# A change to a kernel

A Trainium2 kernel in Tile for eight cores. Each change is traced through the code before it is run; then its result is given, and at the end why.

## The inputs

From the reference program:

~~~python
kernel_name = 'mk_adj_resnorm_d2_adj_256_572df4'
def setup_float32(seed: int = 0):
    np.random.seed(seed)
    _w = jnp.asarray
    def _rec_inputs():
        import jax
        import jax.numpy as jnp
        _gk = jax.random.key(0)
        x = -0.0002928 + 1 * jax.random.normal(jax.random.fold_in(_gk, 1), (16, 1024, 256), jnp.float32)
        _a = jax.random.bernoulli(jax.random.fold_in(_gk, 2), 0.015625, (1024, 1024))
        _a = jnp.logical_or(_a, jnp.swapaxes(_a, -1, -2))
        _a = jnp.logical_or(_a, jnp.eye(1024, dtype=bool))
        _af = _a.astype(jnp.float32)
        _af = _af * jax.random.uniform(jax.random.fold_in(_gk, 3), (1024, 1024), jnp.float32, 0.05, 5.06092)
        adj = _af
        return x, adj
    x, adj = _rec_inputs()
    def _L0_gnn_setup():
        import jax, jax.numpy as jnp
        import numpy as np
        HEADS = 4
        key = jax.random.key(0)
        k1, k2, k3 = jax.random.split(key, 3)
        B, N, C = (16, 1024, 256)
        x = jax.random.normal(k1, (B, N, C), dtype=jnp.float32)
        para = jnp.ones((1, C, 32, 32), dtype=jnp.float32)
        adj = jax.random.normal(k2, (N, N), dtype=jnp.float32)
        kv_w = jax.random.normal(k3, (C, 2 * C), dtype=jnp.float32) * 0.02
        return {'x': x, 'para': para, 'adj': adj, 'kv_w': kv_w}
    _L0_gnn_all = _L0_gnn_setup()
    _L0_gnn_in = {k: v for k, v in _L0_gnn_all.items() if k in ('para', 'kv_w', )}
    del _L0_gnn_all
    def _L1_gnn_setup():
        import jax, jax.numpy as jnp
        import numpy as np
        N = 6890
        B = 32
        IN_DIM = 256
        HID_DIM = 128
        def _make_adj(key):
            a = jax.random.uniform(key, (N, N), dtype=jnp.float32)
            a = (a < 0.001).astype(jnp.float32)
            a = jnp.maximum(a, a.T)
            deg = jnp.sum(a, axis=1, keepdims=True)
            return a / jnp.maximum(deg, 1.0)
        def _graph_conv(x, adj, w_loop, w_neigh, b):
            loop = jnp.einsum('bnd,dh->bnh', x, w_loop)
            neigh = jnp.einsum('nm,bmh->bnh', adj, jnp.einsum('bnd,dh->bnh', x, w_neigh))
            return loop + neigh + b
        key = jax.random.key(0)
        k = jax.random.split(key, 8)
        s1 = 1.0 / np.sqrt(IN_DIM)
        s2 = 1.0 / np.sqrt(HID_DIM)
        return {'x': jax.random.normal(k[0], (B, N, IN_DIM), dtype=jnp.float32), 'adj': _make_adj(k[1]), 'w1_loop': jax.random.normal(k[2], (IN_DIM, HID_DIM), dtype=jnp.float32) * s1, 'w1_neigh': jax.random.normal(k[3], (IN_DIM, HID_DIM), dtype=jnp.float32) * s1, 'b1': jnp.zeros((HID_DIM,), dtype=jnp.float32), 'w2_loop': jax.random.normal(k[4], (HID_DIM, IN_DIM), dtype=jnp.float32) * s2, 'w2_neigh': jax.random.normal(k[5], (HID_DIM, IN_DIM), dtype=jnp.float32) * s2, 'b2': jnp.zeros((IN_DIM,), dtype=jnp.float32)}
    _L1_gnn_all = _L1_gnn_setup()
    _L1_gnn_in = {k: v for k, v in _L1_gnn_all.items() if k in ('w1_loop', 'w1_neigh', 'b1', 'w2_loop', 'w2_neigh', 'b2', )}
    del _L1_gnn_all
    return {
        "x": x,
        "adj": adj,
        "L0_gnn_para": _L0_gnn_in["para"],
        "L0_gnn_kv_w": _L0_gnn_in["kv_w"],
        "L1_gnn_w1_loop": _L1_gnn_in["w1_loop"],
        "L1_gnn_w1_neigh": _L1_gnn_in["w1_neigh"],
        "L1_gnn_b1": _L1_gnn_in["b1"],
        "L1_gnn_w2_loop": _L1_gnn_in["w2_loop"],
        "L1_gnn_w2_neigh": _L1_gnn_in["w2_neigh"],
        "L1_gnn_b2": _L1_gnn_in["b2"],
    }
def setup_inputs():
    return {k: jnp.asarray(v).astype(jnp.bfloat16) for k, v in setup_float32(0).items()}
~~~

## The kernel

This version passes the check below. Parts that the changes do not touch are left out, as marked.

~~~python
import concourse.bass as bass
import concourse.tile as tile
from concourse import mybir
from concourse.libnrt import (
    PhysicalAddress,
    get_dma_mask_from_physical,
    logical_to_physical_core_id,
)
from concourse.masks import make_identity
_N_CORES = 8
F32 = mybir.dt.float32
BF16 = mybir.dt.bfloat16
# ... lines 13 to 15 left out
NB = 2
N = 1024
C = 256
REC_LO = 1e-30
REC_HI = 1e26
def input_shard_spec():
    return {"x": (("core_a", "core_b", "hbm"), None, None)}
class Background:
    def __init__(self):
        self.gens = []
        self.ready = {}
        self.t = 0.0
        self.hold = None
    def push(self, gen, first=False):
        self.gens.insert(0 if first else len(self.gens), gen)
        self.ready[id(gen)] = self.t
    def _advance(self, gen):
        try:
# ... lines 34 to 44 stand in the diff
            gen = self.hold or next((g for g in self.gens if self.ready[id(g)] <= self.t), None)
            if gen is None:
                return
            self._advance(gen)
    def finish(self, gen):
        while gen in self.gens:
            ready = [g for g in self.gens if self.ready[id(g)] <= self.t]
            if self.hold:
                self._advance(self.hold)
            elif gen in ready:
                self._advance(gen)
            elif ready:
                self._advance(ready[0])
            else:
# ... lines 59 to 65 stand in the diff
                self._advance(gen)
def kernel(tc: tile.TileContext, ins: dict, outs: list) -> None:
    nc = tc.nc
    x, adj = ins["x"], ins["adj"]
    out = outs[0]
    kscale = (1.0 + 1e-06) / (8.0 + 1e-06)
    from contextlib import ExitStack
    with ExitStack() as ctx:
        const = ctx.enter_context(tc.sbuf_pool(name="const", bufs=1))
        keep = ctx.enter_context(tc.sbuf_pool(name="keep", bufs=1))
        psum = ctx.enter_context(tc.psum_pool(name="psum", bufs=3))
        ctx.enter_context(tc.manual_schedule(engines={mybir.EngineType.PE}))
        bg = Background()
        pid = nc.sync.partition_id()
        nc.scalar.preload_act_table(ACT.Exp)
        xT = [keep.tile([128, 2, N], BF16, name=f"xT{b}") for b in range(NB)]
        x_nat = [keep.tile([128, 8, C], BF16, name=f"xn{b}") for b in range(NB)]
        adj_n = keep.tile([128, 8, N], BF16, name="adj_n")
        adjT = keep.tile([128, 8, N], BF16, name="adjT")
        para = const.tile([128, 2, N], BF16, name="para")
        kvw = const.tile([128, 2, 2 * C], BF16, name="kvw")
        w1n = const.tile([128, 2, 128], BF16, name="w1n")
        w1l = const.tile([128, 2, 128], BF16, name="w1l")
        w2n = const.tile([128, C], BF16, name="w2n")
        w2l = const.tile([128, C], BF16, name="w2l")
        b1b = const.tile([128, 1], BF16, name="b1b")
        b1 = const.tile([128, 1], F32, name="b1")
        b2p = const.tile([128, C], BF16, name="b2p")
        ones = const.tile([128, 128], BF16, name="ones")
        ident = const.tile([128, 128], BF16, name="ident")
        mhalf = const.tile([128, 8], F32, name="mhalf")
# ... lines 97 to 101 left out
        nc.sync.dma_start(out=x_nat[0][:], in_=x[0].rearrange("(t p) c -> p t c", p=128))
# ... lines 103 to 106 left out
        nc.sync.dma_start(out=x_nat[1][:], in_=x[1].rearrange("(t p) c -> p t c", p=128))
        nc.vector.memset(ones[:], 1.0)
        nc.gpsimd.memset(mhalf[:], -0.5)
        make_identity(nc, ident[:])
        nc.sync.dma_start(out=w1n[:], in_=ins["L1_gnn_w1_neigh"][:, :].rearrange("(k p) m -> p k m", p=128))
# ... lines 112 to 114 left out
        nc.sync.dma_start(out=b1b[:], in_=ins["L1_gnn_b1"][:].unsqueeze(1))
# ... lines 116 to 119 left out
        c_bc = [keep.tile([128, 512 if b == 0 else N], F32, name=f"cbc{b}") for b in range(NB)]
# ... lines 121 to 124 left out
        recs = [keep.tile([128, 8, 4], F32, name=f"recs{b}") for b in range(NB)]
# ... lines 126 to 130 left out
        l1 = ctx.enter_context(tc.sbuf_pool(name="l1", bufs=1))
        stage = nc.dram_tensor("stage", [8, NB, N * C], BF16)
        def wtile(shape, dt=F32):
            return psum.tile(shape, dt, tag="w", name="w", bufs=2)
        def stile(shape):
            return psum.tile(shape, F32, tag="s", name="s")
        def evac(eng, out, in_):
            if eng == "a":
                nc.scalar.activation(out=out, in_=in_, func=ACT.Copy)
            else:
                nc.vector.tensor_copy(out=out, in_=in_)
        cps = {}
        def nb_part(b):
            w2 = wtile([128, 8])
            for t in range(8):
                for k in range(2):
                    nc.tensor.matmul(w2[:, t:t + 1], lhsT=xT[b][:, k, t * 128:(t + 1) * 128], rhs=ones[:, 0:1],
                                     start=(k == 0), stop=(k == 1))
            nc.vector.tensor_scalar(out=nbias[b][:], in0=w2[:], scalar1=-1.0 / 512.0, scalar2=None, op0=ALU.mult)
        def c_part(b, h, w):
            for k in range(2):
                nc.tensor.matmul(w, lhsT=ones[:], rhs=xT[b][:, k, h * 512:(h + 1) * 512], start=(k == 0), stop=(k == 1))
# ... lines 153 to 164 left out
        def v_part(b, t, w):
            for k in range(2):
                nc.tensor.matmul(w, lhsT=xT[b][:, k, t * 128:(t + 1) * 128], rhs=kvw[:, k, C:2 * C],
                                 start=(k == 0), stop=(k == 1))
        def v_evac(b, t0, t1_, w, eng):
            evac(eng, vA[b][:, t0:t1_, :, 0:64], w.rearrange("p t (h d) -> p t h d", h=4))
# ... lines 171 to 177 left out
        def vproj(b):
            for g in range(4):
                w = wtile([128, 2, C])
                for j in range(2):
                    v_part(b, g * 2 + j, w[:, j, :])
                v_evac(b, g * 2, g * 2 + 2, w[:], "v")
                yield "pe", 525
        wg = {}
        def wg_unit(b, h, u, sub_eng):
            th = ph.tile([128, 2, 512], F16, name="th", bufs=3)
            if h is None:
                nc.scalar.activation(out=th[:].rearrange("p a m -> p (a m)"), in_=c_bc[b][:], func=ACT.Tanh,
                                     bias=nbias[b][:, u:u + 1], scale=1.0 / 512.0)
                aj = adj_n[:, u, :].rearrange("p (a m) -> p a m", a=2)
            else:
                src = cps[b][:, 0:512] if h == 0 else c_bc[b][:]
                for j in range(2):
                    nc.scalar.activation(out=th[:, j, :], in_=src, func=ACT.Tanh,
                                         bias=nbias[b][:, 2 * u + j:2 * u + j + 1], scale=1.0 / 512.0)
# ... lines 197 to 235 left out
        flags = set()
        def after(f0, f1, gen):
            while f0 not in flags or f1 not in flags:
                yield "gap", 300
            yield from gen
        pre = {}
        Pt = {}
        sched = {"act": 0.0, "done": []}
        def act(ns):
            sched["act"] = max(sched["act"], bg.t) + ns
        def step(b, h, pr, mt):
            s = stile([128, 2, 512])
            for i in range(2):
                nc.tensor.matmul(s[:, i, :], lhsT=kT[b][i * 64:(i + 1) * 64, pr, mt * 128:(mt + 1) * 128],
                                 rhs=qT[b][i * 64:(i + 1) * 64, pr, h * 512:(h + 1) * 512], start=True, stop=True)
            p = pp.tile([128, 2, 512], BF16, name="p")
            nc.scalar.activation(out=p[:], in_=s[:], func=ACT.Exp, scale=float(kscale))
            Pt[b, h, pr, mt] = p
            if len(sched["done"]) >= 3:
                bg.t = max(bg.t, sched["done"][-3])
            bg.t += 263 if mt % 2 == 0 else 480
            sched["act"] = max(sched["act"], bg.t + 150) + 904
            sched["done"].append(sched["act"])
        def pre_tile(b, h):
            if (b, h) not in pre:
                pre[b, h] = l1.tile([128, 4, C], BF16, name="pre", bufs=2)
            return pre[b, h]
        def pv_norm(b, h, pr, i, w, j0, j1):
            rec = recs[b][:, (h * 2 + pr) * 2 + i, j0:j1]
            nc.vector.reciprocal(out=rec, in_=w[:, j0:j1, 64])
            c0 = pr * 128 + i * 64
            nc.vector.tensor_tensor(out=pre_tile(b, h)[:, j0:j1, c0:c0 + 64], in0=w[:, j0:j1, 0:64],
                                    in1=rec.unsqueeze(2).to_broadcast([128, j1 - j0, 64]), op=ALU.mult)
        def pv(b, h, pr):
            yield "gap", 1300
            ps = [Pt.pop((b, h, pr, mt)) for mt in range(8)]
            for i in range(2):
                w = wtile([128, 4, 65])
                for j in range(4):
                    for mt in range(8):
                        nc.tensor.matmul(w[:, j, :], lhsT=ps[mt][:, i, j * 128:(j + 1) * 128],
                                         rhs=vA[b][:, mt, pr * 2 + i, :], start=(mt == 0), stop=(mt == 7))
                    yield "hold", 290
                pv_norm(b, h, pr, i, w, 0, 4)
            flags.add(("pv", b, h, pr))
        def ln_stats(src, j0, j1, eps, mv, rs):
            n = j1 - j0
            st = l1.tile([128, 4, 6], F32, name="st", bufs=4)
            ve = l1.tile([128, 4], F32, name="ve", bufs=4)
            for j in range(n):
                nc.vector.bn_stats(out=st[:, j, :], in_=src[:, j, :])
            for j in range(n):
                nc.vector.bn_aggr(out=mv[:, j0 + j, :], in_=st[:, j, :])
            nc.vector.tensor_scalar(out=ve[:, 0:n], in0=mv[:, j0:j1, 1], scalar1=float(eps), scalar2=None, op0=ALU.add)
            nc.gpsimd.tensor_tensor(out=rs[:, j0:j1], in0=ve[:, 0:n], in1=mhalf[:, 0:n], op=ALU.pow)
        y3 = {}
        t1 = {}
        yT = {}
        hT = {}
        uT = {}
        def l1_tiles(b):
            if b not in yT:
                yT[b] = l1.tile([128, 2, N], BF16, name="yT", bufs=2)
                t1[b] = l1.tile([128, 8, 128], BF16, name="t1", bufs=2)
                hT[b] = l1.tile([128, N], BF16, name="h1T", bufs=2)
# ... lines 301 to 357 stand in the diff
            for mt in range(4):
                nc.tensor.matmul(w, lhsT=t1[b][:, mt, :], rhs=adjT[:, mt, h * 512:(h + 1) * 512],
                                 start=(mt == 0), stop=False)
                yield "hold", 263
            if h == 0:
                for k in range(2):
                    nc.tensor.matmul(w, lhsT=w1l[:, k, :], rhs=yT[b][:, k, 0:512], start=False, stop=False)
                yield "hold", 525
        def h1_b(b, h, w):
            if h == 1:
                for k in range(2):
                    nc.tensor.matmul(w, lhsT=w1l[:, k, :], rhs=yT[b][:, k, 512:1024], start=False, stop=False)
                yield "hold", 525
            for mt in range(4, 8):
                nc.tensor.matmul(w, lhsT=t1[b][:, mt, :], rhs=adjT[:, mt, h * 512:(h + 1) * 512],
                                 start=False, stop=(mt == 7))
                yield "hold", 263
        def h1_relu(b, h, w, eng):
            sl = slice(h * 512, (h + 1) * 512)
            if eng == "a":
                nc.scalar.activation(out=hT[b][:, sl], in_=w, func=ACT.Relu, bias=b1[:, 0:1])
# ... lines 379 to 395 stand in the diff
                yield "hold", 263
            evac(eng, uT[b][:, h * 512:(h + 1) * 512], w[:])
        def l1_mid(b):
            for h in range(2):
                w = wtile([128, 512])
                yield from h1_a(b, h, w[:])
                yield from h1_b(b, h, w[:])
                h1_relu(b, h, w[:], "v")
            yield "gap", 1300
            for h in range(2):
                yield from h1_tr(b, h, "v")
            yield "gap", 1300
            for h in range(2):
                yield from u_part(b, h, "v")
        zt = {}
        def z_pre(b, t, w):
            nc.tensor.matmul(w, lhsT=ones[:], rhs=b2p[:].unsqueeze(1).to_broadcast([128, 2, C]), start=True, stop=False)
            for j in range(2):
                nc.tensor.matmul(w[:, j, :], lhsT=hT[b][:, (t + j) * 128:(t + j + 1) * 128], rhs=w2l[:], start=False, stop=False)
        def l1_back(b, t, w, tail=False):
            for j in range(2):
                nc.tensor.matmul(w[:, j, :], lhsT=uT[b][:, (t + j) * 128:(t + j + 1) * 128], rhs=w2n[:], start=False,
                                 stop=(j == 1))
            r = l1.tile([128, 2, C], F32, name="r", bufs=3)
            nc.vector.scalar_tensor_tensor(out=r[:], in0=w, scalar=0.0, in1=y3[b, t // 4][:, t % 4:t % 4 + 2, :],
                                           op0=ALU.max, op1=ALU.add)
            mv = l1.tile([128, 2, 2], F32, name="mvb", bufs=4)
            rs = l1.tile([128, 2], F32, name="rsb", bufs=4)
            ln_stats(r[:], 0, 2, 4e-5, mv, rs)
            o = l1.tile([128, 2, C], BF16, name="o", bufs=4)
            if tail:
                nm = l1.tile([128, 2], F32, name="nm", bufs=4)
                nc.vector.scalar_tensor_tensor(out=nm[:], in0=mv[:, :, 0], scalar=-1.0, in1=rs[:], op0=ALU.mult, op1=ALU.mult)
            for j in range(2):
                if tail:
                    nc.scalar.activation(out=o[:, j, :], in_=r[:, j, :], func=ACT.Identity, scale=rs[:, j:j + 1],
                                         bias=nm[:, j:j + 1])
                else:
                    nc.vector.tensor_scalar(out=o[:, j, :], in0=r[:, j, :], scalar1=mv[:, j, 0:1], scalar2=rs[:, j:j + 1],
# ... lines 435 to 455 stand in the diff
            val = nc.values_load(ci[0:1, 0:1], engines=[ET.PE, ET.Activation, ET.DVE, ET.Pool, ET.SP])
            q_ = qT[b][:].rearrange("p a n -> p (a n)")
            k_ = kT[b][:].rearrange("p a n -> p (a n)")
            v_ = vA[b][:].rearrange("p t a d -> p t (a d)")
            p_ = p[:].rearrange("p t c -> p (t c)")
            with tc.If(val < 128 * 16):
                with tc.For_i(0, 8) as it:
                    j, pr = it // 2, it % 2
                    fq = l1.tile([128, 128], BF16, name="fq", bufs=1)
                    fk = l1.tile([128, N], BF16, name="fk", bufs=1)
                    fv = l1.tile([128, 8, 130], BF16, name="fv", bufs=1)
                    nc.vector.tensor_copy(out=fq[:], in_=q_[:, bass.ds(pr * N + j * 128 + h * 512, 128)])
                    nc.vector.tensor_copy(out=fk[:], in_=k_[:, bass.ds(pr * N, N)])
                    nc.vector.tensor_copy(out=fv[:], in_=v_[:, :, bass.ds(pr * 130, 130)])
                    for i in range(2):
                        s = stile([128, N])
                        for hh in range(2):
                            nc.tensor.matmul(s[:, hh * 512:(hh + 1) * 512],
                                             lhsT=fq[i * 64:(i + 1) * 64, :],
                                             rhs=fk[i * 64:(i + 1) * 64, hh * 512:(hh + 1) * 512],
                                             start=True, stop=True)
                        mx = l1.tile([128, 1], F32, name="fmx", bufs=1)
                        nc.vector.tensor_reduce(out=mx[:], in_=s[:], op=ALU.max, axis=mybir.AxisListType.X)
                        nc.vector.tensor_scalar(out=mx[:], in0=mx[:], scalar1=-float(kscale), scalar2=None, op0=ALU.mult)
                        scr = l1.tile([128, 2 * N], BF16, name="scr", bufs=1)
                        fe, ft = scr[:, 0:N], scr[:, N:2 * N].rearrange("p (t c) -> p t c", t=8)
                        den = l1.tile([128, 1], F32, name="fden", bufs=1)
                        nc.scalar.activation(out=fe, in_=s[:], func=ACT.Exp, scale=float(kscale), bias=mx[:, 0:1],
                                             accum_out=den[:])
                        nc.vector.reciprocal(out=den[:], in_=den[:])
                        wt = wtile([128, 8, 128], BF16)
                        for mt in range(8):
                            nc.tensor.transpose(wt[:, mt, :], fe[:, mt * 128:(mt + 1) * 128], ident[:])
                        nc.vector.tensor_copy(out=ft, in_=wt[:])
                        wo = wtile([128, 64])
                        for mt in range(8):
                            nc.tensor.matmul(wo[:], lhsT=ft[:, mt, :], rhs=fv[:, mt, i * 65:i * 65 + 64],
                                             start=(mt == 0), stop=(mt == 7))
                        nc.vector.tensor_scalar(out=p_[:, bass.ds(j * C + pr * 128 + i * 64, 64)], in0=wo[:],
                                                scalar1=den[:, 0:1], scalar2=None, op0=ALU.mult)
                nc.vector.tensor_tensor(out=p[:], in0=p[:], in1=x_nat[b][:, h * 4:(h + 1) * 4, :], op=ALU.add)
                ln_stats(p[:], 0, 4, 1e-5, mv, rs)
        def l1_rest(b):
            yield from l1_mid(b)
            for t in range(0, 8, 2):
                w = wtile([128, 2, C])
                z_pre(b, t, w[:])
                yield "hold", 525
                l1_back(b, t, w[:])
                yield "pe", 263
        cc = ctx.enter_context(tc.collective(replica_groups=[list(range(8))], shared_outs=[stage[:]], sems=8))
        state = {"entered": False, "n": 0}
        def send(b, t0, nt, o):
# ... lines 509 to 511 left out
            sv = stage[:, b, lo * C:hi * C]
            ov = out[:, :, :].rearrange("(r b) n c -> b r n c", b=2)[b]
            nc.sync.dma_start(out=ov[0, lo:hi].rearrange("(t p) c -> p t c", p=128), in_=o[:])
            for arm in tc.SwitchCoreId([mybir.EngineType.Pool], n=256):
# ... lines 516 to 524 left out
                        ps = logical_to_physical_core_id(base + r, par, trn_type="TRN2")
                        total += get_dma_mask_from_physical(ps, root).bit_count()
                    cc.wait_inc(sem, total, acquire=[sv])
                else:
                    pa = PhysicalAddress.from_phys(root, node_id=arm.node_id_4)
                    cc.remote_dma(sv[rank].rearrange("(t p c) -> p t c", p=128, c=C), o[:], remote_sem=sem,
                                  pid=pa.pnc, routing_id=pa.rid,
                                  dma_engine_mask=get_dma_mask_from_physical(arm.pa.phys, root))
            state["entered"] = True
            with tc.If(pid == 0):
                nc.sync.dma_start(out=ov[1:8, lo:hi].rearrange("r (p f) c -> p r (f c)", p=128),
                                  in_=sv[1:8].rearrange("r (p f) -> p r f", p=128))
# ... lines 537 to 556 stand in the diff
            for h in range(2):
                k_part(0, kc, h, wk[kc][:, h * 512:(h + 1) * 512])
        for u in range(4):
            wg_unit(0, 0, u, "v")
# ... lines 561 to 583 stand in the diff
        bg.push(gA)
# ... lines 585 to 591 stand in the diff
            for g in need.get((b, h, pr), []):
                bg.finish(g)
            for mt in range(8):
                step(b, h, pr, mt)
                if mt % 2:
                    bg.fill(max(sched["done"][-2], bg.t + 1500))
            if (b, h, pr) != last:
                bg.push(pv(b, h, pr), first=True)
            if pr == 1 and (b, h) != (1, 1):
# ... lines 601 to 647 stand in the diff
~~~

## The check

Each version is built for the chip and then run in the instruction-level simulator with its race detector on. The run must end, and the outputs must be finite and agree with the reference within bounds. A version can fail by a data race, a semaphore race, a deadlock, NaN or inf, wrong values, a read of memory that it has not written, or a refusal by the build. The simulator fills memory that was never written with NaN and refuses most reads of bytes that still belong to an earlier tile. Tile gives a tile its slot at its first write; tiles of one tag take their slots in the order in which the code first writes them, while other ready work may be reordered; a deadlock over slots is found when the kernel is built.

## Change 1, to the kernel above

~~~diff
--- before.py
+++ after.py
@@ -34,11 +34,15 @@
             kind, ns = next(gen)
         except StopIteration:
             self.gens.remove(gen)
-            self.hold = None
+            if self.hold is gen:
+                self.hold = None
             return
         if kind != "gap":
             self.t += ns
-        self.hold = gen if kind == "hold" else None
+        if kind == "hold":
+            self.hold = gen
+        elif self.hold is gen:
+            self.hold = None
         self.ready[id(gen)] = self.t + (ns if kind == "gap" else 0)
     def fill(self, until):
         while self.t < until:
@@ -59,7 +63,9 @@
                 self.t = min(self.ready[id(g)] for g in self.gens)
     def flush(self):
         while self.gens:
-            gen = self.hold or next((g for g in self.gens if self.ready[id(g)] <= self.t), None)
+            first = self.gens[0]
+            gen = first if self.ready[id(first)] <= self.t else self.hold or next(
+                (g for g in self.gens if self.ready[id(g)] <= self.t), None)
             if gen is None:
                 self.t = min(self.ready[id(g)] for g in self.gens)
             else:
@@ -301,57 +307,49 @@
                 uT[b] = l1.tile([128, N], BF16, name="uT", bufs=2)
                 for h in range(2):
                     y3[b, h] = l1.tile([128, 4, C], BF16, name="y3", bufs=4)
-        def front_stats(b, h, tail):
-            p = pre_tile(b, h)
+        def mv_rs():
             mv = l1.tile([128, 4, 2], F32, name="mva", bufs=4)
             rs = l1.tile([128, 4], F32, name="rsa", bufs=4)
-            step_ = 2 if tail else 4
-            for j0 in range(0, 4, step_):
-                j1 = j0 + step_
-                nc.vector.tensor_tensor(out=p[:, j0:j1, :], in0=p[:, j0:j1, :], in1=x_nat[b][:, h * 4 + j0:h * 4 + j1, :],
-                                      op=ALU.add)
-                ln_stats(p[:, j0:j1, :], j0, j1, 1e-5, mv, rs)
-            return p, mv, rs
-        def l1_front(b, h, tail=False):
+            return mv, rs
+        def y_transpose(b, h, j0, n, y, w):
+            for ct in range(2):
+                for j in range(n):
+                    nc.tensor.transpose(w[:, ct, j * 128:(j + 1) * 128], y[:, j, ct * 128:(ct + 1) * 128], ident[:])
+        def t1_part(b, h, j0, n, w):
+            for j in range(n):
+                t = h * 4 + j0 + j
+                for k in range(2):
+                    nc.tensor.matmul(w[:, j, :], lhsT=yT[b][:, k, t * 128:(t + 1) * 128], rhs=w1n[:, k, :],
+                                     start=(k == 0), stop=(k == 1))
+        def y3_part(b, h, j0, n, y):
+            nc.gpsimd.tensor_scalar(out=y3[b, h][:, j0:j0 + n, :], in0=y, scalar1=3.0, scalar2=0.0, op0=ALU.mult, op1=ALU.add)
+        def l1_front(b, h):
             l1_tiles(b)
-            step_ = 2 if tail else 4
             yield "gap", 1000
             cb = guard_count(b, h)
-            p, mv, rs = front_stats(b, h, tail)
+            p = pre_tile(b, h)
+            mv, rs = mv_rs()
+            nc.vector.tensor_tensor(out=p[:], in0=p[:], in1=x_nat[b][:, h * 4:h * 4 + 4, :], op=ALU.add)
+            ln_stats(p, 0, 4, 1e-5, mv, rs)
             yield "gap", 1000
-            ci = guard_flag(cb)
+            ci = guard_flag(cb, wtile([128, 16])[:])
             yield "gap", 2500
             fallback(b, h, ci, p, mv, rs)
-            ys = {}
-            for j0 in range(0, 4, step_):
-                y = l1.tile([128, step_, C], BF16, name="y%d" % step_, bufs=2 if tail else 1)
-                for j in range(step_):
-                    nc.vector.tensor_scalar(out=y[:, j, :], in0=p[:, j0 + j, :], scalar1=mv[:, j0 + j, 0:1],
-                                            scalar2=rs[:, j0 + j:j0 + j + 1], op0=ALU.subtract, op1=ALU.mult)
-                ys[j0] = y
+            y = l1.tile([128, 4, C], BF16, name="y4", bufs=1)
+            for j in range(4):
+                nc.vector.tensor_scalar(out=y[:, j, :], in0=p[:, j, :], scalar1=mv[:, j, 0:1], scalar2=rs[:, j:j + 1],
+                                        op0=ALU.subtract, op1=ALU.mult)
             yield "gap", 1400
-            for j0 in range(0, 4, step_):
-                j1 = j0 + step_
-                y = ys[j0]
-                w = wtile([128, 2, step_ * 128], BF16)
-                for ct in range(2):
-                    for j in range(step_):
-                        nc.tensor.transpose(w[:, ct, j * 128:(j + 1) * 128], y[:, j, ct * 128:(ct + 1) * 128], ident[:])
-                n0 = (h * 4 + j0) * 128
-                evac("a" if tail else "v", yT[b][:, :, n0:n0 + step_ * 128], w[:])
-                nc.gpsimd.tensor_scalar(out=y3[b, h][:, j0:j1, :], in0=y[:], scalar1=3.0, scalar2=0.0, op0=ALU.mult, op1=ALU.add)
-                yield "pe", 150 * step_
+            w = wtile([128, 2, 512], BF16)
+            y_transpose(b, h, 0, 4, y, w)
+            evac("v", yT[b][:, :, h * 512:(h + 1) * 512], w[:])
+            y3_part(b, h, 0, 4, y[:])
+            yield "pe", 600
             yield "gap", 1000
-            for j0 in range(0, 4, step_):
-                j1 = j0 + step_
-                w = wtile([128, step_, 128])
-                for j in range(step_):
-                    t = h * 4 + j0 + j
-                    for k in range(2):
-                        nc.tensor.matmul(w[:, j, :], lhsT=yT[b][:, k, t * 128:(t + 1) * 128], rhs=w1n[:, k, :],
-                                         start=(k == 0), stop=(k == 1))
-                evac("v", t1[b][:, h * 4 + j0:h * 4 + j1, :], w[:])
-                yield "pe", 150 * step_
+            w = wtile([128, 4, 128])
+            t1_part(b, h, 0, 4, w)
+            evac("v", t1[b][:, h * 4:h * 4 + 4, :], w[:])
+            yield "pe", 600
             flags.add(("front", b, h))
             yield "gap", 1000
         def h1_a(b, h, w):
@@ -379,17 +377,17 @@
             else:
                 nc.vector.tensor_scalar(out=hT[b][:, sl], in0=w, scalar1=b1[:, 0:1], scalar2=0.0, op0=ALU.add, op1=ALU.max)
         hn = {}
-        def h1_tr(b, h, eng):
+        def h1_tr(b, h, eng, wt=None):
             if b not in hn:
                 hn[b] = l1.tile([128, 8, 128], BF16, name="h1n", bufs=2)
-            wt = wtile([128, 4, 128], BF16)
+            wt = wt or wtile([128, 4, 128], BF16)
             for j in range(4):
                 t = h * 4 + j
                 nc.tensor.transpose(wt[:, j, :], hT[b][:, t * 128:(t + 1) * 128], ident[:])
             evac(eng, hn[b][:, h * 4:(h + 1) * 4, :], wt[:])
             yield "pe", 280
-        def u_part(b, h, eng):
-            w = wtile([128, 512])
+        def u_part(b, h, eng, w=None):
+            w = w or wtile([128, 512])
             for mt in range(8):
                 nc.tensor.matmul(w[:], lhsT=hn[b][:, mt, :], rhs=adjT[:, mt, h * 512:(h + 1) * 512],
                                  start=(mt == 0), stop=(mt == 7))
@@ -435,21 +433,18 @@
                                             op0=ALU.subtract, op1=ALU.mult)
             send(b, t, 2, o)
         def guard_count(b, h):
+            cl = l1.tile([128, 16], F32, name="cl", bufs=2)
             ok = l1.tile([128, 16], BF16, name="ok", bufs=2)
-            ok2 = l1.tile([128, 16], BF16, name="ok2", bufs=2)
-            cnt = l1.tile([128, 1], F32, name="cnt", bufs=2)
-            cb = l1.tile([128, 1], BF16, name="cb", bufs=2)
             rv = recs[b][:, h * 4:(h + 1) * 4, :].rearrange("p a c -> p (a c)")
-            nc.vector.tensor_scalar(out=ok[:], in0=rv, scalar1=REC_LO, scalar2=None, op0=ALU.is_ge)
-            nc.vector.scalar_tensor_tensor(out=ok2[:], in0=rv, scalar=REC_HI, in1=ok[:], op0=ALU.is_le, op1=ALU.mult)
-            nc.vector.tensor_reduce(out=cnt[:], in_=ok2[:], op=ALU.add, axis=mybir.AxisListType.X)
-            nc.vector.tensor_copy(out=cb[:], in_=cnt[:])
-            return cb
-        def guard_flag(cb):
-            ci = l1.tile([128, 1], mybir.dt.int32, name="ci", bufs=2)
-            w = wtile([128, 1])
-            nc.tensor.matmul(w[:], lhsT=ones[:], rhs=cb[:], start=True, stop=True)
-            nc.vector.tensor_copy(out=ci[:], in_=w[:])
+            nc.gpsimd.tensor_scalar(out=cl[:], in0=rv, scalar1=REC_LO, scalar2=REC_HI, op0=ALU.max, op1=ALU.min)
+            nc.vector.tensor_tensor(out=ok[:], in0=cl[:], in1=rv, op=ALU.is_equal)
+            return ok
+        def guard_flag(ok, w):
+            cf = l1.tile([1, 1], F32, name="cf", bufs=2)
+            ci = l1.tile([1, 1], mybir.dt.int32, name="ci", bufs=2)
+            nc.tensor.matmul(w, lhsT=ones[:], rhs=ok[:], start=True, stop=True)
+            nc.vector.tensor_reduce(out=cf[:], in_=w[0:1, :], op=ALU.add, axis=mybir.AxisListType.X)
+            nc.vector.tensor_copy(out=ci[:], in_=cf[:])
             return ci
         def fallback(b, h, ci, p, mv, rs):
             ET = mybir.EngineType
@@ -537,20 +532,20 @@
         def drain(g):
             for _ in g:
                 pass
-        junk = const.tile([128, 512], BF16, name="junk")
-        nc.vector.memset(junk[:], 1.0)
         wm = stile([128, N])
         def warm(n):
             for _ in range(n):
-                nc.tensor.matmul(wm[:, 0:256], lhsT=junk[:, 0:128], rhs=junk[:, 0:256], start=True, stop=True)
-        warm(15)
-        wc = stile([128, N])
+                nc.tensor.matmul(wm[:, 0:256], lhsT=ones[:], rhs=ones[:].unsqueeze(1).to_broadcast([128, 2, 128]),
+                                 start=True, stop=True)
+        warm(17)
+        nb_part(0)
+        wc = stile([128, 512])
         cps[0] = wc
-        c_part(0, 0, wc[:, 0:512])
-        nb_part(0)
-        c_part(0, 1, wc[:, 512:1024])
-        warm(4)
-        nc.vector.tensor_copy(out=c_bc[0][:], in_=wc[:, 512:1024])
+        c_part(0, 0, wc[:])
+        wc1 = wtile([128, 512])
+        c_part(0, 1, wc1[:])
+        nc.vector.tensor_copy(out=c_bc[0][:], in_=wc1[:])
+        warm(2)
         wk = [None, None]
         for kc in range(2):
             wk[kc] = stile([128, N])
@@ -561,23 +556,21 @@
         for kc in range(2):
             evac("a", kT[0][:, kc, :], wk[kc][:])
         wgs = [wtile([128, 512]) for _ in range(2)]
-        wv = [None, None]
-        for u in range(4):
-            for t in (2 * u, 2 * u + 1):
-                for ct in range(2):
-                    nc.tensor.matmul(wgs[ct][:], lhsT=x_nat[0][:, t, ct * 128:(ct + 1) * 128], rhs=wg[0, 0, t],
-                                     start=(t == 0), stop=(t == 7))
-            if u == 3:
-                break
-            if u >= 1:
-                wv[u - 1] = stile([128, 4, C])
-                for j in range(4):
-                    v_part(0, (u - 1) * 4 + j, wv[u - 1][:, j, :])
+        for t in range(8):
+            if t == 0:
+                nc.tensor.matmul(wgs[0][:, 0:256], lhsT=ones[:], rhs=ones[:].unsqueeze(1).to_broadcast([128, 2, 128]),
+                                 start=True, stop=True)
+                for _ in range(5):
+                    nc.tensor.matmul(wgs[0][:, 0:256], lhsT=ones[:],
+                                     rhs=ones[:].unsqueeze(1).to_broadcast([128, 2, 128]), start=True, stop=True)
+            for ct in range(2):
+                nc.tensor.matmul(wgs[ct][:], lhsT=x_nat[0][:, t, ct * 128:(ct + 1) * 128], rhs=wg[0, 0, t],
+                                 start=(t == 0), stop=(t == 7))
         for ct in range(2):
             g_evac(0, 0, ct, wgs[ct][:])
-        for g in range(2):
-            v_evac(0, g * 4, g * 4 + 4, wv[g][:], "a")
         gA = chain(wg_units(0, 1, "v"), gpart(0, 1))
+        gV = vproj(0)
+        bg.push(gV)
         gB = chain(cstats(1), wg_units(1, None, "p"), gpart(1, 0))
         gB2 = chain(kproj(1), vproj(1))
         gC = after(("g", 1, 0), ("g", 1, 0), gpart(1, 1))
@@ -585,7 +578,7 @@
         bg.push(gB)
         bg.push(gB2)
         bg.push(gC)
-        need = {(0, 1, 0): [gA], (1, 0, 0): [gB, gB2], (1, 1, 0): [gC]}
+        need = {(0, 0, 1): [gV], (0, 1, 0): [gA], (1, 0, 0): [gB, gB2], (1, 1, 0): [gC]}
         order = [(b, h, pr) for b in range(NB) for h in range(2) for pr in range(2)]
         last = order[-1]
         for (b, h, pr) in order:
@@ -601,47 +594,99 @@
                 bg.push(after(("pv", b, h, 0), ("pv", b, h, 1), l1_front(b, h)), first=True)
             if (b, h, pr) == (0, 1, 1):
                 bg.push(after(("front", 0, 0), ("front", 0, 1), l1_rest(0)))
-        def last_pv():
+        def stileb(shape):
+            return psum.tile(shape, BF16, tag="s", name="s")
+        def free(gen):
+            for kind, ns in gen:
+                yield ("pe" if kind == "hold" else kind), ns
+        def tail():
             b, h, pr = last
-            yield "gap", 700
+            l1_tiles(b)
+            p = pre_tile(b, h)
+            xh = x_nat[b][:, h * 4:h * 4 + 4, :]
+            mv, rs = mv_rs()
+            st = l1.tile([128, 4, 2, 6], F32, name="stt", bufs=1)
+            while ("pv", 1, 1, 0) not in flags:
+                yield "gap", 100
+            nc.vector.tensor_tensor(out=p[:, :, 0:128], in0=p[:, :, 0:128], in1=xh[:, :, 0:128], op=ALU.add)
+            for j in range(4):
+                nc.vector.bn_stats(out=st[:, j, 0, :], in_=p[:, j, 0:128])
             ps = [Pt.pop((b, h, pr, mt)) for mt in range(8)]
             wl = stile([128, 2, 512])
             wl = [wl[:, i, 0:260].rearrange("p (t d) -> p t d", d=65) for i in range(2)]
             for mt in range(8):
+                yield "gap", max(0, sched["done"][mt - 8] + 200 - bg.t)
                 for i in range(2):
                     for j in range(4):
                         nc.tensor.matmul(wl[i][:, j, :], lhsT=ps[mt][:, i, j * 128:(j + 1) * 128],
                                          rhs=vA[b][:, mt, pr * 2 + i, :], start=(mt == 0 and j == 0),
                                          stop=(mt == 7 and j == 3))
                 yield "pe", 290
+            rec = recs[b][:, (h * 2 + pr) * 2:(h * 2 + pr) * 2 + 2, :]
+            for i in range(2):
+                nc.vector.reciprocal(out=rec[:, i, :], in_=wl[i][:, :, 64])
+            ok = guard_count(b, h)
             for j0 in (0, 2):
-                for i in range(2):
-                    pv_norm(b, h, pr, i, wl[i], j0, j0 + 2)
-            flags.add(("pv", b, h, pr))
-        def tail():
+                for j in (j0, j0 + 1):
+                    for i in range(2):
+                        sl = slice(pr * 128 + i * 64, pr * 128 + i * 64 + 64)
+                        nc.vector.scalar_tensor_tensor(out=p[:, j, sl], in0=wl[i][:, j, 0:64], scalar=rec[:, i, j:j + 1],
+                                                       in1=xh[:, j, sl], op0=ALU.mult, op1=ALU.add)
+                    nc.vector.bn_stats(out=st[:, j, 1, :], in_=p[:, j, 128:256])
+                    nc.vector.bn_aggr(out=mv[:, j, :], in_=st[:, j].rearrange("p a c -> p (a c)"))
+                ve = l1.tile([128, 4], F32, name="ve", bufs=4)
+                nc.vector.tensor_scalar(out=ve[:, 0:2], in0=mv[:, j0:j0 + 2, 1], scalar1=1e-5, scalar2=None, op0=ALU.add)
+                nc.gpsimd.tensor_tensor(out=rs[:, j0:j0 + 2], in0=ve[:, 0:2], in1=mhalf[:, 0:2], op=ALU.pow)
             wh = stile([128, N])
-            for h in range(2):
-                yield from h1_a(1, h, wh[:, h * 512:(h + 1) * 512])
-            while ("front", 1, 1) not in flags:
-                yield "gap", 200
-            yield "gap", 600
-            for h in range(2):
-                yield from h1_b(1, h, wh[:, h * 512:(h + 1) * 512])
-                h1_relu(1, h, wh[:, h * 512:(h + 1) * 512], "va"[h])
-            yield "gap", 400
-            for h in range(2):
-                yield from h1_tr(1, h, "va"[h])
-            yield "gap", 600
-            zs = [stile([128, 4, C]) for _ in range(2)]
-            for h in range(2):
-                yield from u_part(1, h, "a")
-                for t in range(h * 4, h * 4 + 4, 2):
-                    z_pre(1, t, zs[t // 4][:, t % 4:t % 4 + 2, :])
+            while ("front", 1, 0) not in flags:
+                yield "gap", 100
+            yield from free(h1_a(1, 0, wh[:, 0:512]))
+            ci = guard_flag(ok, stile([128, 16])[:])
+            yield from free(h1_a(1, 1, wh[:, 512:1024]))
+            yield "gap", 1500
+            fallback(b, h, ci, p, mv, rs)
+            y = l1.tile([128, 4, C], BF16, name="y4", bufs=1)
+            nm = l1.tile([128, 4], F32, name="nm4", bufs=1)
+            nc.vector.scalar_tensor_tensor(out=nm[:], in0=mv[:, :, 0], scalar=-1.0, in1=rs[:], op0=ALU.mult, op1=ALU.mult)
+            for j in (0, 2, 1, 3):
+                if j < 2:
+                    nc.vector.tensor_scalar(out=y[:, j, :], in0=p[:, j, :], scalar1=mv[:, j, 0:1], scalar2=rs[:, j:j + 1],
+                                            op0=ALU.subtract, op1=ALU.mult)
+                else:
+                    nc.scalar.activation(out=y[:, j, :], in_=p[:, j, :], func=ACT.Identity, scale=rs[:, j:j + 1],
+                                         bias=nm[:, j:j + 1])
+            yield "gap", 900
+            for j0 in (0, 2):
+                w = stileb([128, 2, 256])
+                y_transpose(b, h, j0, 2, y[:, j0:j0 + 2, :], w)
+                n0 = (h * 4 + j0) * 128
+                evac("va"[j0 // 2], yT[b][:, :, n0:n0 + 256], w[:])
+                yield "pe", 270
+            y3_part(b, h, 0, 4, y[:])
+            yield "gap", 300
+            for j0 in (0, 2):
+                w = stile([128, 2, 128])
+                t1_part(b, h, j0, 2, w)
+                evac("va"[j0 // 2], t1[b][:, h * 4 + j0:h * 4 + j0 + 2, :], w[:])
+                yield "pe", 270
+            yield "gap", 300
+            for hh in range(2):
+                sl = wh[:, hh * 512:(hh + 1) * 512]
+                yield from free(h1_b(1, hh, sl))
+                h1_relu(1, hh, sl, "va"[hh])
+            for hh in range(2):
+                if hh == 0:
+                    yield "gap", 100
+                yield from h1_tr(1, hh, "va"[hh], stileb([128, 4, 128]))
+                yield "gap", 300
+            zs = [None, None]
+            for hh in range(2):
+                yield from free(u_part(1, hh, "av"[hh], stile([128, 512])))
+                zs[hh] = stile([128, 4, C])
+                for t in range(hh * 4, hh * 4 + 4, 2):
+                    z_pre(1, t, zs[hh][:, t % 4:t % 4 + 2, :])
+                for t in range(hh * 4, hh * 4 + 4, 2):
+                    l1_back(1, t, zs[hh][:, t % 4:t % 4 + 2, :], tail=True)
                 yield "pe", 1050
-            for t in range(0, 8, 2):
-                l1_back(1, t, zs[t // 4][:, t % 4:t % 4 + 2, :], tail=True)
-                yield "pe", 263
-        bg.push(after(("front", 1, 0), ("front", 1, 0), tail()), first=True)
-        bg.push(after(("pv", 1, 1, 0), ("pv", 1, 1, 1), l1_front(1, 1, tail=True)), first=True)
-        bg.push(last_pv(), first=True)
+        bg.push(tail(), first=True)
         bg.flush()
~~~

### Trace

1. Diff in order.
 - `_advance`: hold is cleared only by its owner.
 - `flush`: a ready `gens[0]` goes ahead of the holder.
 - `l1_front`: split into helpers, tag "y2" gone, `y4` keeps one buffer.
 - `h1_tr`, `u_part`: optional PSUM tile.
 - `guard_count`, `guard_flag`: clamp and compare, 16-column matmul, `cl`, `cf`, `ci` [1,1].
 - Prologue: `junk` gone, `wc` one bank, `wc1` on tag w, `wv` gone, filler matmuls in `wgs[0]`.
 - `gV = vproj(0)` runs in the background, with `need` at (0,0,1).
 - `last_pv`, the last front and `tail` merge into one `tail` on tag s.

2. PSUM total. Tag w's largest shapes are [128,2,512] BF16 and [128,2,C] F32, 2048 bytes: one bank, two slots. Tag s's largest is [128,N] F32, 4096 bytes: two banks, three slots. 2 + 6 = 8 banks. `stileb([128,4,128])` is 1 KiB and raises nothing.

3. Prologue. `warm` uses `ones`, written by `nc.vector.memset(ones[:], 1.0)`, so the read has a writer. The moving operand is [128,2,128] with a zero step, 256 elements, into `wm[:, 0:256]`, also 256. `z_pre` already feeds a broadcast of that kind, but with a 3-D output; here the output is 2-D. Counts agree; whether the builder compares ranks is not printed. This stays as a small risk.

4. `wc` is now [128,512]. Which code reads columns 512 and up? `wg_unit` uses `cps[b][:, 0:512]` for h=0 and `c_bc[b]` for h=1. `c_bc[0]` is [128,512] and is copied from `wc1`. No reader goes past the new width. s slots: wm, wc, wk0 fill three; wk1 needs one back. wm's last write is `warm(2)`, which precedes wk0, so its slot returns. On tag w, nb_part's `w2` and `wc1` are both evacuated by DVE.

5. `wgs[0]` fillers: six matmuls with start=True on columns 0:256, then t=0 writes all 512 with start=True. The Trainium skill's PSUM page says a start matmul overwrites, and that PE matmuls complete in program order. Nothing of the fillers survives; t=7 closes the group.

6. Is `vA[0]` complete before pv(0,0,0) reads it? Steps of (0,0,0) run first, then `bg.push(pv(...), first=True)`, then the next trip calls `finish(gV)` before any step or fill. In `finish`, a holder advances first, otherwise gV if ready. vproj yields only "pe", so `ready[gV] = t` always; pv is never chosen there. All four trips (t = 0-1, 2-3, 4-5, 6-7) are emitted before pv's matmuls. Closed.

7. Guard arithmetic. `cl = min(max(rv, 1e-30), 1e26)` equals rv for any in-range value, so `ok` is 1. The matmul with ones gives 128 in each of 16 columns; the reduction over row 0 gives 2048, exact in fp32. `val < 128 * 16` is false, and the fallback is skipped. `values_load` reads `ci[0:1, 0:1]`, which exists. GpSimd touches only SBUF (`recs`, `cl`). An out-of-range value differs and lowers the count, as intended.

8. Recs in tail. (h*2+pr)*2 = 6, so rows 6 and 7 are written by the two reciprocals; rows 4 and 5 come from pv(1,1,0), whose flag is awaited. `guard_count(1, 1)` reads rows 4..7. All are written.

9. Tail statistics. Columns 0:128 of p come from pv(1,1,0), then x is added and `bn_stats` fills `st[:, j, 0]`. Columns 128:256 come from i=0 (128:192) and i=1 (192:256) with `rec` times w plus x, then `st[:, j, 1]`. `bn_aggr` receives 12 numbers, two equal chunks of 128. Every byte of p and st is written first. `rs` for pairs 0:2 and 2:4 is filled, and `nm` = -mean*rs matches the Identity activation for j = 2 and 3.

10. Last PV. Each `wl[i]` is 260 floats in its own bank; the first matmul at mt=0, j=0 has start, and j=1..3 overwrite cleared bits. Other generators may interleave, but they work in w banks. `sched["done"][mt - 8]` indexes -8..-1, valid after 64 steps.

11. Does overriding a hold in `flush` break w tiles? Tail is `gens[0]`. Its explicit PSUM tiles are all tag s: wl, wh, guard, two y transposes, two t1, two h1_tr, then u and z. Only `fallback` calls `wtile`. At that point l1_rest(0) may hold one open w slot across the If. Inside, `wt` takes the other; `wo` needs it after `nc.vector.tensor_copy(out=ft, in_=wt[:])`, which precedes wo's matmuls because they read ft. One free slot suffices from a free pool. Could two be open? Non-tail generators still obey the hold, and "pe" yields in vproj, l1_front and l1_rest come after evacuation. At most one is open.

12. s slots in tail. wh stays open from h1_a to h1_relu, leaving two. wl is released by the DVE operations, the guard tile by the reduction. y tiles and t1 tiles alternate with their evacuations. After relu: htr0, htr1, u0, zs0, u1, zs1; each reuse waits on readers that depend on earlier PE work only. For zs0, `l1_back` needs uT, evacuated from u0 already issued. No cycle shows.

13. wh banks: half 0 and half 1 sit in separate banks, each opened by h1_a with start at mt=0 and continued in h1_b with start=False. The guard tile between them is in another slot, so its start clears nothing there. t1 rows 0..3 need front(1,0), which is awaited; rows 4..7 are evacuated before h1_b.

14. SBUF tags. `y4` has one buffer: front(1,0)'s y has had its transpose and `y3_part` emitted before its flag, so tail's y follows without a circular wait. `mva` has four allocations for four buffers. `pre_tile(1, 1)` is named early, but takes a slot at its first write. `junk` and y2 outweigh the small additions, so space falls.

15. Flush termination. Polling yields "gap", 100, so when tail is not ready others advance or t jumps to the minimum. A zero gap leaves tail ready and moves to the next statement. The hold survives tail's advances, since `self.hold is gen` is tested.

16. Final half. z_pre opens whole banks (t%4 = 0 and 2), l1_back adds without start, and uT columns for hh are evacuated first. Sends go out in the order t = 0, 2, 4, 6 for batch 1, possibly mixed with batch 0; their semaphore selection is left out, and the printed sequence is one build for all cores.

17. Weighing: no certain fault. The riskiest new access is tail running `fallback` while another generator keeps a w slot; it closes on the copy of `wt` before `wo`. Residual risk lies in operand rank checks and left-out send lines. The forecast is a pass.

Verdict before the run: it passes the check (chance of passing: 77 in 100).

### Result

The version deadlocked.

~~~text
concourse.bass_interp.DeadlockException: Deadlock detected!
Tile w_2007 (needed by I-1978, BassTileConditionalBlock from kernel.py::456) is waiting for a slot of tag 'w' (without tag= or offset=, a tile's tag is its name) of pool 'psum' (bufs=2); only 1 of that tag's slots is held (by w_1947), but this control-flow block can't start until as many are free as its body uses.
If the tiles on a line above must be live at the same time, raise bufs= for their tag or give some of them another tag.
Core 0, ins I-2072, InstTensorScalarPtr from kernel.py::650 deadlocked waiting for instruction I-2065, InstBNStatsAggregate from kernel.py::294 to complete in instruction I-2072
Core 0, ins I-2072, InstTensorScalarPtr from kernel.py::650 deadlocked waiting for instruction I-2066, InstBNStatsAggregate from kernel.py::294 to complete in instruction I-2072
Core 0, ins I-2072, InstTensorScalarPtr from kernel.py::650 deadlocked waiting for instruction I-2069, InstTensorTensor from kernel.py::296 to complete in instruction I-2072
Core 0, ins I-2073, InstTensorScalarPtr from kernel.py::653 deadlocked waiting for instruction I-2069, InstTensorTensor from kernel.py::296 to complete in instruction I-2073
Core 0, ins I-2073, InstTensorScalarPtr from kernel.py::653 deadlocked waiting for instruction I-2026, InstTensorScalarPtr from kernel.py::489 to complete in instruction I-2073
Core 0, ins I-2073, InstTensorScalarPtr from kernel.py::653 deadlocked waiting for instruction I-2056, InstTensorScalarPtr from kernel.py::489 to complete in instruction I-2073
Core 0, ins I-2073, InstTensorScalarPtr from kernel.py::653 deadlocked waiting for instruction I-2064, InstBNStatsAggregate from kernel.py::294 to complete in instruction I-2073
Core 0, 
~~~

## Trying a fix

The message, cut at its end, says that the block at line 456, the `If` of `fallback`, needs `w_2007` while `w_1947` holds one of tag w's two slots; as the message puts it, this block can't start until as many of them are free as its body uses. The body uses both, through `wt` and `wo`. The new `flush` advances ready `gens[0]`, the tail, past a holder, likely `l1_rest(0)` between "hold" yields. Its remaining TensorE work and evacuation then follow the block, so the slot cannot be freed first. The tensor-scalar lines 650 and 653 only wait on the block's results. One repair is to emit no `fallback` while a w tile is open. Waiting there on `bg.hold` keeps the tail's other overtaking; `l1_front` never overtakes a holder, so its call can stay.

~~~diff
--- before.py
+++ after.py
@@ -645,4 +645,6 @@
             yield from free(h1_a(1, 1, wh[:, 512:1024]))
             yield "gap", 1500
+            while bg.hold:
+                yield "gap", 100
             fallback(b, h, ci, p, mv, rs)
             y = l1.tile([128, 4, C], BF16, name="y4", bufs=1)
~~~

A gap from the tail leaves another generator's hold alone, so `flush` advances the holder until it closes its w tile and yields "pe" or "gap", or ends. Both w slots can then be freed by work ahead of the block. The holder needs nothing from the tail, so the loop ends. On tag s only `wh` stays open, leaving two slots for the body's two uses. The risk is a second fault hidden by the deadlock, in the new tail or in left-out lines. Chance of passing: 79 in 100.

The patched version passed the check.

The run confirms that the tail's block can be placed once no generator holds a w tile; it was not run on a chip. That `l1_rest(0)` was the holder rests partly on left-out lines. The patch cures the fault, and gives up only the tail's overtaking of a holder at that block.

## Why change 1 failed

Tile schedules an `If` as one discrete unit, so TensorE work that stands behind it under `tc.manual_schedule` cannot free a slot that it needs on entry. The body writes four tiles of tag w, `wt` and `wo` once for each `i`, over `bufs=2`. The old `flush` took `self.hold or next(` first, which closed the holder's tile before another generator could emit the block.

On a chip. The build stops while the instructions are being ordered, so no program exists and nothing reaches a chip.

The trace in hindsight. Step 11 went wrong. It found the right place, a w tile held open across the `If`, and then closed with "One free slot suffices from a free pool", because `wo` could follow the copy of `wt`. That treats the block body like straight code, with slots recycled tile by tile, and assumes that a block may start with fewer free slots than its body uses. Step 17 rested on the same closure. Step 15 holds for the Python loop in `flush`, but that loop ending says nothing about slots.

Step 14's slot count for `mva` holds: `mv_rs()` is called in three `l1_front` generators and in `tail`, four in all. The residual risks named in step 17, operand rank and unseen send lines, were not what failed, and the patched version passed with both as they were.

To carry over. When a scheduling change lets one generator run inside another's hold, compare the slots of each tag that a control-flow block emitted there uses with those free at its entry, and check whether the holder's releasing instructions come later on a manually ordered engine.
